# A change to a kernel

A Trainium2 kernel in raw Bass. Each change is traced through the code before it is run; then its result is given, and at the end why.

## The inputs

From the reference program:

~~~python
kernel_name = 'mk_decoder_postln_d1_seqx_r4_4fc5f6'
~~~

The reference program's inputs, by name, type and shape:

~~~text
x: float32 [2, 512, 1024]
ctx_4096: float32 [2, 1024, 1024]
L0_attn_wq: float32 [4096, 1024]
L0_attn_wk: float32 [1024, 1024]
L0_attn_wv: float32 [1024, 1024]
L0_attn_wo: float32 [1024, 4096]
L0_xattn_x1_scale: float32 [1]
L0_xattn_x1_zp: float32 [1]
L0_xattn_x2_scale: float32 [1]
L0_xattn_x2_zp: float32 [1]
L0_ffn_w_gate: float32 [2752, 1024]
L0_ffn_w_up: float32 [2752, 1024]
L0_ffn_w_down: float32 [1024, 2752]
~~~

## The kernel

This version passes the check below. Parts that the changes do not touch are left out, as marked.

~~~python
from contextlib import ExitStack
import concourse.bass as bass
from concourse import mybir
F32 = mybir.dt.float32
F32R = mybir.dt.float32r
BF16 = mybir.dt.bfloat16
U32 = mybir.dt.uint32
U8 = mybir.dt.uint8
I32 = mybir.dt.int32
ALU = mybir.AluOpType
ACT = mybir.ActivationFunctionType
AX_X = mybir.AxisListType.X
P = 128
BATCH, SEQ, DM = 2, 512, 1024
TOK = BATCH * SEQ
TILES = TOK // P
TPB = SEQ // P
DC = DM // P
HQ, HKV, HD = 32, 8, 128
GROUP = HQ // HKV
UNITS = GROUP * BATCH
KCTX = 1024
KC = KCTX // P
FFN = 2752
FC = -(-FFN // P)
REST = FFN - (FC - 1) * P
SAMPLE = 256
HALF = 512
NH = DM // HALF
SCALE = float(HD) ** -0.5
EPS = 1e-5
MASKED = -3.0e38
ROUND = 12582912.0
QMAX = 255.0
LOW_BY_POOL = 6
CENTRE = 128.0
PA11, PS2, PA12, PS3, PS1, PA22, PS4 = range(7)
PRODUCTS = (PA11, PS2, PA12, PS3, PS1, PA22, PS4)
FIRST_ORDER = (PA11, PS1, PA12, PS2, PS3, PA22, PS4)
# ... lines 40 to 50 stand in the diff
def wait(engine, semaphore, count):
    if not isinstance(count, int) or count > 0:
        engine.wait_ge(semaphore, count)
def build(nc, x_rows, x_cols, w_att, ctx_rows, x1_scale, x1_zp, x2_scale, x2_zp, w_gu, w_down, out):
    with ExitStack() as stack:
        def sem(name):
            return stack.enter_context(nc.semaphore(name))
        at = [(nc.sbuf_base + 63) // 64 * 64]
        def place(name, shape, dtype, offset=None):
            size = 4 if dtype in (F32, F32R, U32) else 2 if dtype == BF16 else 1
            for n in shape[1:]:
                size *= n
            if offset is None:
                offset = at[0]
                at[0] += (size + 63) // 64 * 64
            return nc.alloc_sbuf_tensor_at(name, shape, dtype, offset=offset)
        at_ident = at[0]
        ident = place("ident", [P, P], F32)
        ident_bf = place("ident_bf", [P, P], BF16)
        later = place("later", [P, P], F32)
        masked = place("masked", [P, P], F32)
        upto = place("upto", [P, P], F32)
        ones_bf = place("ones_bf", [P, P], BF16)
        prm = place("prm", [P, 24], F32)
        row_max = place("row_max", [P, 2, TPB], F32)
        exp_bias = place("exp_bias", [P, 2, TPB], F32)
        row_sum = place("row_sum", [P, 2, TPB], F32)
        row_inv = place("row_inv", [P, 2, TPB], F32)
        ln = place("ln", [P, 4, 24], F32)
        shift = place("shift", [P, 2, 1], F32)
        misfits = place("misfits", [P, 3], F32)
        misfit = place("misfit", [P, 1], BF16)
        general = place("general", [P, 1], I32)
        at_resid = at[0]
        xo_h, xo_l = [None] * 7, [None] * 7
        xo_at = [0] * 7
        for i in (PS1, PA22, PS3, PS2, PA12, PS4, PA11):
            xo_at[i] = at[0]
            xo_h[i] = place(f"xo_h{i}", [P, KH, SEQ], F32R)
            xo_l[i] = place(f"xo_l{i}", [P, KH, SEQ], F32R)
        at_k = at[0]
        k_h = [place("k_h0", [P, SEQ], F32R), None]
        k_l = [place("k_l0", [P, SEQ], F32R), None]
        v_h = [place("v_h0", [P, TPB, HD], F32R), None]
        v_l = [place("v_l0", [P, TPB, HD], F32R), None]
# ... lines 96 to 219 left out
        wp_kept = [sem("wp_kept0"), sem("wp_kept1")]
# ... lines 221 to 265 left out
        sizes_ready = sem("sizes_ready")
# ... lines 267 to 270 left out
        fu_checked = sem("fu_checked")
        fu_added = sem("fu_added")
        fu_kept = [sem("fu_kept0"), sem("fu_kept1")]
# ... lines 274 to 276 left out
        u_silu = sem("u_silu")
        u_product = sem("u_product")
        u_step = sem("u_step")
        u_sized = sem("u_sized")
        u_signed = sem("u_signed")
        u_stored = sem("u_stored")
# ... lines 283 to 321 left out
        def contexts(g, j, first, last):
            if not first and not last and j in (1, 3):
# ... lines 324 to 364 left out
        def x_arrived(engine, block, c):
            if block == X11:
                engine.wait_ge(x_part[block][c], 16)
            elif block == X12:
# ... lines 369 to 403 left out
        def is_down(s):
            return s >= EARLY_GU if s < EARLY else (s - EARLY) % UNITS >= 6
        def size_of(s):
            return 2 if is_down(s) else s % 2
        def tile_of(g, s, gu, dn, gu_lead=0, lead=0):
            if s < EARLY:
                return dn[FC - EARLY_D + s - EARLY_GU + lead] if is_down(s) else gu[FC - 1 + gu_lead, s]
            j = s - EARLY
# ... lines 412 to 414 left out
        def place_of(s):
            return s % 2 + (2 if s >= EARLY else 0)
        def unit_at(s):
            return f_down[place_of(s)] if is_down(s) else f_unit[place_of(s)]
        def early_tile(n, k):
            if n < UNITS_FROM or n >= UNITS_FROM + len(EARLY_STEPS) or k not in EARLY_STEPS[n - UNITS_FROM]:
                return None
            before = EARLY_STEPS[:n - UNITS_FROM]
            return sum(len(steps) for steps in before) + EARLY_STEPS[n - UNITS_FROM].index(k)
# ... lines 424 to 428 left out
        PAIRS = FC // 2
# ... lines 430 to 442 left out
        def _(sp):
# ... lines 444 to 458 left out
            def keep(n, i):
                if i == PS3:
                    sp.wait_ge(c1_done, copy_count(n, C_11))
                    sp.dma_start(quad_rows(n, 0, 0), c_1[:, :]).then_inc(c11_kept, 16)
                if i == PS1:
                    sp.wait_ge(sums_done, corner_count(n, C_22))
                    sp.dma_start(quad_rows(n, 1, 1), c_22[:, :]).then_inc(c22_kept, 16)
                if i == PA22:
                    sp.wait_ge(sums_done, corner_count(n, C_21))
                    sp.dma_start(quad_rows(n, 1, 0), c_3[:, :]).then_inc(c21_kept, 16)
                if i == PS4:
                    sp.wait_ge(sums_done, corner_count(n, C_12))
                    sp.dma_start(quad_rows(n, 0, 1), c_2[:, :]).then_inc(c12_kept, 16)
# ... lines 472 to 496 left out
            def keep_head(g, h, e, count):
                sp.wait_ge(wp_low, count)
                sp.dma_start(wo_high[g + 1, h], plain(wp_h[e][:, :])).then_inc(wp_kept[e], 16)
                sp.dma_start(wo_low[g + 1, h], plain(wp_l[e][:, :])).then_inc(wp_kept[e], 16)
            def load_tile(g, s):
                sp.dma_start(f_raw[place_of(s)][:, :], tile_of(g, s, w_gu, w_down)).then_inc(fr_loaded[s % 2], 16)
            def keep_tile(g, s):
                n = s if g is None else g * UNITS + (s - UNITS)
                sp.wait_ge(fu_checked, n + 1)
                unit = f_down[place_of(s)][:, :] if is_down(s) else plain(f_unit[place_of(s)][:, :])
                if g is None and not is_down(s):
                    joined = u_gu[FC - 1 + 10, 0].rearrange("p (c r) -> p c r", r=P)
                    sp.dma_start(joined[:, :, s * REST:(s + 1) * REST],
                                 unit.rearrange("p (c r) -> p c r", r=P)[:, :, 0:REST]).then_inc(fu_kept[s % 2], 16)
                    return
                sp.dma_start(tile_of(g, s, u_gu, u_dn, 10, 3), unit).then_inc(fu_kept[s % 2], 16)
            def tiles_slot(g, j, first, last):
                if first:
                    if j == UNITS - 1:
                        sp.wait_ge(prod_done, last_product(PS3))
                        load_tile(1, EARLY)
                    return
                if j > 0:
                    keep_tile(g, EARLY + j - 1)
                elif not (isinstance(g, int) and g == 1):
                    keep_tile(g - 1, EARLY + UNITS - 1)
                if j + 1 < UNITS:
                    load_tile(g, EARLY + j + 1)
                elif not last:
                    load_tile(g + 1, EARLY)
# ... lines 527 to 530 left out
            def slot(g, j, first, last):
                if not (last and j + 2 >= UNITS):
                    load_query(g, j + 2)
                if first and j < 6:
                    for event in SLOT_PRODUCTS[j]:
                        keep(*late_product(event))
# ... lines 537 to 544 left out
                if first and j in (4, 5):
# ... lines 546 to 548 left out
                if first and j == 7:
                    for i, source in ((S1, x1_scale), (Z1, x1_zp), (S2, x2_scale), (Z2, x2_zp)):
                        sp.dma_start(param(i), source.rearrange("(a b) -> a b", a=1).to_broadcast([P, 1])).then_inc(prm_loaded, 16)
                if not first and j in (0, 2):
                    if last:
                        for odd in range(2):
                            load_context(2 * (HKV - 2) + j + odd, odd)
                    else:
                        load_context(g * 2 + (j // 2 - 2), j // 2)
                tiles_slot(g, j, first, last)
            sp.dma_start(a_block(0, 0, 0), w_att[0, 0][:, 0:HALF]).then_inc(first_raw[0], 16)
            for block in (X11, X12, X21, X22):
                half, b = (block == X21 or block == X22), (block == X12 or block == X22)
                for c in range(KH):
                    part = {X11: c, X12: c // 2}.get(block, 0)
                    sp.dma_start(x_raw(block, c), x_cols[half * KH + c, :, b * SEQ:(b + 1) * SEQ]).then_inc(x_part[block][part], 16)
                if block == X11:
                    sp.dma_start(raw[0][:, 1, :], w_att[1, 0]).then_inc(first_raw[1], 16)
                if block == X12:
                    sp.dma_start(a_block(0, 0, 1), w_att[0, 0][:, HALF:DM]).then_inc(first_raw[2], 16)
            load_quad(1)
            load_quad(2)
            sp.wait_ge(c1_done, 1)
            sp.dma_start(quad_rows(0, 0, 0), c_1[:, :]).then_inc(c11_kept, 16)
            sp.wait_ge(c1_done, 2)
            sp.dma_start(quad_rows(0, 1, 0), c_3[:, :]).then_inc(c21_kept, 16)
            sp.wait_ge(c1_done, 3)
            sp.dma_start(quad_rows(0, 0, 1), c_2[:, :]).then_inc(c12_kept, 16)
            sp.wait_ge(c1_done, 4)
            sp.dma_start(quad_rows(0, 1, 1), c_22[:, :]).then_inc(c22_kept, 16)
            for n in range(1, QUADS - 2):
                if n == QUADS - 4:
                    wait_kept(12)
                    for e in range(2):
                        sp.wait_ge(wp_kept[e], 32 * HQ // 2)
                    load_key(0, 0)
                    load_query(0, 0)
                    load_value(0, 0)
                load_quad(n + 2)
                if n == QUADS - 3:
                    load_query(0, 1)
                head = 2 * (n - HEADS_FROM)
                if n == 1:
                    for e in range(2):
                        load_head(0, e, e, None)
                    for i, source in enumerate((w_gu[0, 0], w_gu[0, 1], w_down[0])):
                        sp.dma_start(sample[:, i, :], source[0:1, 0:SAMPLE].to_broadcast([P, SAMPLE])).then_inc(sample_loaded, 16)
                if n == UNITS_FROM:
                    for s in range(2):
# ... lines 598 to 608 stand in the diff
                        if head + 2 < HQ:
                            load_head((head + 2) // GROUP, (head + 2) % GROUP + e, e, None)
            keep_tile(None, EARLY - 1)
            for j in range(UNITS):
                slot(0, j, True, False)
            wait_kept(QUADS)
            for j in range(UNITS):
                slot(1, j, False, False)
            with sp.Fori(2, HKV - 1) as g:
                for j in range(UNITS):
                    slot(g, j, False, False)
            for j in range(UNITS):
                slot(HKV - 1, j, False, True)
            def load_units(c, k, before):
                if before is not None:
                    sp.wait_ge(u_done, before)
                for i in range(2):
                    sp.dma_start(plain(w_h[:, 2 * k + i, :]), u_gu[c + 10, i]).then_inc(u_loaded[k], 16)
            def load_down(c):
                sp.dma_start(d_unit[:, c, :], u_dn[c + 3]).then_inc(ud_loaded, 16)
            keep_tile(HKV - 1, EARLY + UNITS - 1)
            sp.wait_ge(wo_done, OUT_BLOCKS)
            for e in range(2):
                sp.wait_ge(fu_kept[e], 16 * U_TILES // 2)
            path = choose(sp)
            with sp.If(path == 0):
                for k in range(2):
                    load_units(k, k, None)
                sp.wait_ge(cross_done, TILES)
                sp.wait_ge(x1_columns, TILES)
                load_units(2, 0, 3)
                load_units(3, 1, 4)
                with sp.Fori(1, PAIRS - 2) as pair:
                    for k in range(2):
                        load_units(pair * 2 + (2 + k), k, pair * 4 + (2 + 2 * k))
                        load_down(pair * 2 + (k - 2))
                load_units(FC - 2, 0, (PAIRS - 2) * 4 + 2)
                load_down(FC - 6)
                sp.wait_ge(u_done, (PAIRS - 2) * 4 + 4)
                sp.dma_start(plain(w_h[:, 2, :]), u_gu[FC - 1 + 10, 0]).then_inc(u_loaded[1], 16)
                for c in range(FC - 5, FC - 1):
                    load_down(c)
                sp.dma_start(d_unit[P - REST:P, FC - 1, :], u_dn[FC - 1 + 3][0:REST, :]).then_inc(ud_loaded, 16)
                sp.dma_start(d_unit[0:P - REST, FC - 1, :], u_dn[FC - 1 + 3][REST:P, :]).then_inc(ud_loaded, 16)
# ... lines 653 to 679 left out
        def _(pe):
# ... lines 681 to 805 left out
            def slot_of(g, j, first, last):
                early = first and j < 6
                scores(g, j)
                if early:
                    for event in SLOT_PRODUCTS[j]:
# ... lines 811 to 813 left out
                if not first or j >= 2:
                    values(g, j - 2)
                if not first or j >= 1:
# ... lines 817 to 887 left out
            with pe.Fori(1, HQ // 4 + 1) as r:
# ... lines 889 to 891 left out
            for n in range(HQ // 2 + HEADS_FROM, QUADS - 2):
# ... lines 893 to 917 left out
            def joined_products(m):
                i, b = unit_of(m, True)
                pe.wait_ge(u_loaded[1], (PAIRS - 1) * 32 + 16)
                pe.wait_ge(u_product, (PAIRS - 1) * 4 + m - 3)
# ... lines 922 to 945 left out
            def unit_down(t, k, first):
                pe.wait_ge(lhs_ready, t + 1)
                if first:
                    pe.wait_ge(u_product, 2 * FC)
                for half in range(NH):
                    if not first:
# ... lines 952 to 988 left out
            with pe.If(path == 0):
# ... lines 990 to 1003 left out
                with pe.Fori(1, PAIRS - 1) as pair:
                    for m in range(4):
                        unit_products(pair, m, False)
                for m in range(4):
                    if m % 2 == 0:
                        unit_products(PAIRS - 1, m, True)
# ... lines 1010 to 1020 left out
            with pe.Else():
# ... lines 1022 to 1030 left out
                with pe.Fori(1, PAIRS) as pair:
# ... lines 1032 to 1043 left out
        def _(act):
# ... lines 1045 to 1089 left out
            def value_high(g, b):
                act.wait_ge(vt_done, g * BATCH + (b + 1))
                wait(act, pv_done, g * UNITS + (b - 1) * GROUP)
                act.activation(v_h[b][:, :, :], qt(turn_ps), ACT.Copy).then_inc(v_high, 1)
            def copy_current(g, j):
                n = g * UNITS + j
                act.wait_ge(scores_done, n + 1)
                wait(act, pt_done, n - 1)
                act.activation(prob[:, j % 2, 1:TPB, :], score_ps[:, 1:TPB, P:2 * P], ACT.Copy).then_inc(cur_copied, 1)
            def exponentials(g, j):
                par = j % 2
                act.wait_ge(bias_ready, g * UNITS + (j + 1))
                for a in range(TPB):
                    last = act.activation(prob[:, par, a, :], prob[:, par, a, :], ACT.Exp,
                                          bias=exp_bias[:, par, a:a + 1], scale=SCALE,
                                          accum_out=row_sum[:, par, a:a + 1])
                last.then_inc(exp_done, 1)
            def probs_high(g, j):
                n = g * UNITS + j
                act.wait_ge(pt_done, n + 1)
                wait(act, p_masked, n)
                act.activation(pt_h[:, :, :], qt(turn_ps), ACT.Copy).then_inc(p_high, 1)
            def sums_high(g, j):
                n = g * UNITS + j
                par, b, h = unit(j)
                act.wait_ge(pv_done, n + 1)
                if h == 0:
                    if isinstance(g, int) and g == 0:
                        act.wait_ge(prod_done, last_product((PA11, PS4)[b]))
                    else:
                        act.wait_ge(wo_done, g * 16 + (j // GROUP - 1) * 8)
                act.activation(o_h[b][:, h, :], o_ps, ACT.Copy).then_inc(o_high, 1)
            def head_high(n, e):
                act.wait_ge(wp_loaded[e], n * 16 + (16 - HEADS_FROM * 16))
                if isinstance(n, int):
                    if n == HEADS_FROM:
                        act.wait_ge(prod_done, 8)
                    else:
                        act.wait_ge(wp_kept[e], (n - HEADS_FROM) * 32)
                else:
                    act.wait_ge(wp_kept[e], n * 32 - HEADS_FROM * 32)
                act.activation(wp_h[e][:, :], wp_raw[e][:, :], ACT.Copy).then_inc(wp_high, 1)
            def make_tile(g, s):
                e = s % 2
# ... lines 1134 to 1139 stand in the diff
                act.activation(ctx_raw[:, odd, :], ctx_raw[:, odd, :], ACT.Relu,
                               bias=param(Z2), scale=param(R2)).then_inc(ctx_scaled, 1)
            def quantise_context(k, odd):
                act.wait_ge(ctx_rounded, k + 1)
                act.activation(ctx_q[:, k if isinstance(k, int) else bass.ds(k, 1), :], ctx_raw[:, odd, :], ACT.Identity,
                               bias=param(UNROUND)).then_inc(ctx_quant, 1)
            def slot_of(g, j, first, last):
                events = SLOT_PRODUCTS[j] if first and j < 6 else ()
                def late(event):
                    n, i = late_product(event)
                    behind(n, i, n + 1, (n + 1) // 2, (n + 1) % 2, n + 1 < QUADS)
                copy_current(g, j)
                if not (last and j == UNITS - 1):
                    query_high(g, j + 1)
                for k, odd, loads in contexts(g, j - 1, first, last):
                    quantise_context(k, odd)
                for event in events[:1]:
                    late(event)
                exponentials(g, j)
                for event in events[1:]:
# ... lines 1160 to 1165 stand in the diff
                    if first and j == 2:
                        act.wait_ge(w_low, block_count(QUADS - 2, PS4))
                    key_high(g, j // GROUP + 1)
                if j % GROUP == 0:
                    value_high(g, j // GROUP)
                for k, odd, loads in contexts(g, j, first, last):
                    act.wait_ge(prm_ready, 1)
                    scale_context(k, odd, loads)
                if not first:
                    make_tile(g, EARLY + j)
            plain_block(PA11, 0, 0, 0)
            for c in range(KH):
                x_split(X11, c)
            plain_block(PS1, 1, 0, 1)
            for c in range(KH):
                x_split(X12, c)
            plain_block(PA12, 0, 1, 2)
            plain_block(PA22, 1, 1, 1)
            for block in (X21, X22):
                for c in range(KH):
                    x_split(block, c)
            for c in range(KH):
                x_sum_split(PS1, c)
            block_high(1, 0, 1, PA11)
            plain_copy(0, 0, c_1)
            block_high(1, 0, 1, PS1)
            plain_copy(1, 7, c_3)
            plain_copy(2, 1, c_2)
            block_high(1, 0, 1, PA12)
            block_high(1, 0, 1, PS2)
            plain_copy(3, 6, c_22)
            for c in range(KH):
                x_sum_split(PS2, c)
            first_sum(1)
            block_high(1, 0, 1, PS3)
            for c in range(KH):
                x_sum_split(PS3, c)
            block_high(1, 0, 1, PA22)
            for c in range(KH):
                x_sum_split(PA22, c)
            block_high(1, 0, 1, PS4)
            block_high(2, 1, 0, PA11)
            for i in PRODUCTS[1:]:
                behind(1, i, 2, 1, 0, True)
            with act.Fori(1, HQ // 4 + 1) as r:
                for odd in range(2):
                    for i in PRODUCTS:
# ... lines 1213 to 1221 stand in the diff
                    if early_tile(n, k) is not None:
                        make_tile(None, early_tile(n, k))
            for n in range(QUADS - 4, QUADS - 2):
                for k, i in enumerate(PRODUCTS):
                    behind(n, i, n + 1, (n + 1) // 2, (n + 1) % 2, True)
                    if early_tile(n, k) is not None:
                        make_tile(None, early_tile(n, k))
# ... lines 1229 to 1237 stand in the diff
                for j in range(UNITS):
                    slot_of(g, j, False, False)
            for j in range(UNITS):
                slot_of(HKV - 1, j, False, True)
            def root(k, t):
                act.wait_ge(ln_var[k], t + 1)
                act.activation(ln_of(k, t)[:, 15:16], ln_of(k, t)[:, 14:15], ACT.Sqrt).then_inc(ln_root[k], 1)
            def normed(k, t):
                act.wait_ge(ln_scale[k], t + 1)
                act.activation(resid[:, t, :], resid[:, t, :], ACT.Identity, bias=ln_of(k, t)[:, 20:21],
                               scale=ln_of(k, t)[:, 19:20]).then_inc(ln_done[k], 1)
            def scale_rows(t):
                act.wait_ge(ln_done[0], t + 1)
                if t == 0:
                    act.wait_ge(misfit_row, 1)
                    for e in range(2):
                        act.wait_ge(fu_kept[e], 16 * U_TILES // 2)
                wait(act, x_quant, t - 1)
                act.activation(x_scaled[:, t % 2, :], resid[:, t, :], ACT.Relu,
                               bias=param(Z1), scale=param(R1)).then_inc(x_scaled_done, 1)
            def copy_turned(t):
                act.wait_ge(xq_turned, t + 1)
                wait(act, cross_done, t - 1)
                act.activation(x_qt[:, t % 2], bank(4).bitcast(BF16).rearrange("p (c q) -> p c q", c=DC),
                               ACT.Copy).then_inc(xq_ready, 1)
            def row_shift(t):
                act.wait_ge(rows_summed, t + 1)
                wait(act, x1_moved, t - 1)
                act.activation(shift[:, t % 2, :], bank(5)[:, 0:1], ACT.Copy, scale=param(NZ2S)).then_inc(shift_ready, 1)
            def columns_high(t):
                act.wait_ge(x2_turned, t + 1)
                if t == 0:
                    act.wait_ge(ctx_quant, BATCH * KC)
                act.activation(xt_h[:, :, t * P:(t + 1) * P], ps[:, 2:4, :].rearrange("p a (c q) -> p (a c) q", q=P),
                               ACT.Copy)
            def columns_whole(t):
                wait(act, x2_low, t)
                act.activation(x2_whole[:, :, :], ps[:, 2:4, :].rearrange("p a (c q) -> p (a c) q", q=P),
                               ACT.Copy).then_inc(x2_copied, 1)
            def slot(i):
                if 4 <= i < TILES + 4:
                    root(1, i - 4)
                if 1 <= i < TILES + 1:
                    normed(0, i - 1)
                if 5 <= i < TILES + 5:
                    columns_high(i - 5)
                if 3 <= i < TILES + 3:
                    row_shift(i - 3)
                if 1 <= i < TILES + 1:
                    scale_rows(i - 1)
                if 2 <= i < TILES + 2:
                    copy_turned(i - 2)
                if 5 <= i < TILES + 5:
                    columns_whole(i - 5)
                if i < TILES:
                    root(0, i)
                if 4 <= i < TILES + 4:
                    normed(1, i - 4)
            g = HKV - 1
            sums_high(g, 6)
            probs_high(g, 7)
            slot(0)
            sums_high(g, 7)
            for i in range(1, TILES + 5):
                slot(i)
            def unit_silu(pair, m, joined):
                n = pair * 4 + m
                act.wait_ge(u_done, n + 1)
                wait(act, u_product, n - 1)
                if isinstance(n, int) and n == 0:
                    act.wait_ge(x_quant, TILES)
                    act.wait_ge(xq_turned, TILES)
                if joined:
                    act.activation(u_act[P - REST:P, 1, :], bank(U_BANK[m])[0:REST, :], ACT.Silu,
                                   scale=param(SIZE_G128)[0:REST, :]).then_inc(u_silu, 1)
                    return
                act.activation(u_act[:, m % 2, :], bank(U_BANK[m]), ACT.Silu, scale=param(SIZE_G128)).then_inc(u_silu, 1)
            def unit_size(pair, m):
                act.wait_ge(u_product, pair * 4 + (m + 1))
                act.activation(u_size[:, m % 2, :], u_val[:, m % 2, :], ACT.Abs).then_inc(u_sized, 1)
            def unit_store(pair, m, by_batch):
                i, b = unit_of(m, by_batch)
# ... lines 1320 to 1341 stand in the diff
                               scale=-1.0).then_inc(lhs_ready, 1)
            def unit_out(t, half):
                n = t * NH + half
                act.wait_ge(y_done, n + 1)
                wait(act, y_added2, n - 1)
                values = bank(U_BANK[t % 2] + half)
                act.activation(y_size[:, half, :], values, ACT.Abs, scale=param(SIZE_D128))
                act.activation(y_sign[:, half, :], values, ACT.Sign).then_inc(y_read, 1)
            def gate_act(pair, m):
                n = pair * 4 + m
                act.wait_ge(gu_done, n + 1)
                wait(act, v_done, n - 1)
                act.activation(silu[:, m % 2, :], bank(2 * m), ACT.Silu, scale=1.0 / 128.0).then_inc(silu_done, 1)
                act.wait_ge(bounded, n + 1)
                i, b = m % 2, m // 2
                act.activation(inter[:, pair * 2 + i, b * SEQ:(b + 1) * SEQ], act_i[:, m % 2, :], ACT.Relu,
                               bias=param(TOP), scale=-1.0).then_inc(inter_done, 1)
            def gate_act_pair(pair, last):
                for m in range(4):
                    gate_act(pair, m)
                    if m >= 2 and not last:
                        for i in range(2):
                            act.wait_ge(f_loaded[i], pair * 32 + (32 + 16 * (m - 2) + 16))
                            act.activation(w_h[:, 2 * (m - 2) + i, :], w_raw[:, i, :], ACT.Copy).then_inc(f_high, 1)
            def down_high(part, c, i, slot, fresh):
                n = c + part * FC
                act.wait_ge(d_loaded[i], (c - i) * 8 + (part * FC * 8 + 16))
                if fresh and part == 0:
                    act.wait_ge(gu_done, 2 * FC - 1 + c // 2)
                elif fresh and c == 3:
                    act.wait_ge(down_done, TPB)
                elif fresh:
                    act.wait_ge(d_used, FC - 3 + c)
                else:
                    act.wait_ge(d_used, c + (part * (FC - 1) - 3))
                act.activation(w_h[:, slot, :], w_raw[:, i, :], ACT.Copy).then_inc(d_high, 1)
                if part == 0 and fresh:
                    act.wait_ge(inter_done, 2 * FC)
                act.activation(xt_h[:, slot, 0:SEQ], inter[:, c, part * SEQ:(part + 1) * SEQ], ACT.Identity,
                               bias=param(TOP128), scale=-128.0).then_inc(inter_ready, 1)
            def copy_left(part, t):
                act.wait_ge(down_done, part * TPB + t + 1)
                if part == 1 and t == 0:
                    act.wait_ge(g_done, TPB)
                act.activation(dn_v[:, t, 0:HALF], bank(t * NH), ACT.Copy).then_inc(dn_left, 1)
            def general_root(n):
                act.wait_ge(g_var, n + 1)
# ... lines 1389 to 1400 stand in the diff
                        root(2, t - 1)
                    unit_out(t, 1)
                    if t + 2 < TILES:
                        stage(t + 2)
                    if t > 0:
                        normed(2, t - 1)
                root(2, TILES - 1)
            with act.Else():
                act.wait_ge(wo_done, OUT_BLOCKS)
                for c in range(2):
                    for i in range(2):
                        act.wait_ge(f_loaded[i], c * 16 + 16)
                        act.activation(w_h[:, 2 * c + i, :], w_raw[:, i, :], ACT.Copy).then_inc(f_high, 1)
                gate_act_pair(0, False)
                with act.Fori(1, FC // 2 - 1) as pair:
                    gate_act_pair(pair, False)
                gate_act_pair(FC // 2 - 1, True)
                for part in range(2):
                    off = part * (FC % 4)
                    for c in range(4):
                        if part == 1 and c == 3:
                            for t in range(TPB):
                                copy_left(0, t)
                        down_high(part, c, c % 2, (c + off) % 4, True)
                    with act.Fori(0, DN_TURNS) as r:
                        for k in range(4):
                            down_high(part, r * 4 + (4 + k), k % 2, (k + off) % 4, False)
                        if part == 1:
                            general_root(r)
                    for c in range(FC - 2, FC):
                        down_high(part, c, c % 2, (c + off) % 4, False)
                for t in range(TPB):
                    copy_left(1, t)
                for t in range(TPB):
                    general_root(TPB + t)
        @block.gpsimd
        def _(pool):
            pool.memset(ident[:, :], 0.0).then_inc(consts, 1)
            pool.memset(later[:, :], 1.0).then_inc(consts, 1)
            pool.memset(ones_bf[:, :], 1.0).then_inc(consts, 1)
            pool.memset(masked[:, :], 0.0).then_inc(consts, 1)
            pool.memset(upto[:, :], 1.0).then_inc(consts, 1)
            pool.wait_ge(consts, 5)
            pool.affine_select(out=ident[:, :], in_=ident[:, :], compare_op=ALU.not_equal, fill=1.0, base=0,
# ... lines 1445 to 1489 left out
            def slot_of(g, j, first, last):
                events = SLOT_PRODUCTS[j] if first and j < 6 else ()
# ... lines 1492 to 1497 left out
                if not first or j >= 1:
# ... lines 1499 to 1509 left out
            with pool.Fori(1, HQ // 4 + 1) as r:
# ... lines 1511 to 1515 left out
            for n in range(HQ // 2 + HEADS_FROM, QUADS - 4):
# ... lines 1517 to 1571 left out
            with pool.If(path != 0):
                pool.wait_ge(cross_done, TILES)
                with pool.Fori(0, PAIRS) as pair:
# ... lines 1575 to 1586 left out
        def _(dve):
# ... lines 1588 to 1698 left out
            def find_sizes():
# ... lines 1700 to 1708 left out
                dve.tensor_scalar(param(SIZE_D128), param(SIZE_D), 128.0, None, ALU.mult).then_inc(sizes_ready, 1)
            def add_misfits(n, s):
                dve.wait_ge(fu_checked, n + 1)
                wait(dve, fu_added, n)
                dve.tensor_tensor(misfits[:, 0:1], misfits[:, 0:1], misfits[:, 1 + s % 2:2 + s % 2], ALU.add).then_inc(fu_added, 1)
            def check_tile(g, s):
# ... lines 1715 to 1720 left out
                dve.scalar_tensor_tensor(out=raw, in0=unit, scalar=param(SIZE_G + size_of(s)), in1=raw, op0=ALU.mult,
                                         op1=ALU.not_equal, accum_out=misfits[:, 1 + s % 2:2 + s % 2]).then_inc(fu_checked, 1)
# ... lines 1723 to 1726 left out
            def slot_of(g, j, first, last):
                events = SLOT_PRODUCTS[j] if first and j < 6 else ()
# ... lines 1729 to 1736 left out
                if not first and j > 0:
                    check_tile(g, EARLY + j - 1)
# ... lines 1739 to 1741 left out
                if not first or j >= 2:
                    sums_low(g, j - 2)
                if not first or j >= 1:
# ... lines 1745 to 1749 left out
                if not first and j == UNITS - 1:
                    check_tile(g, EARLY + j)
                for k, odd, loads in contexts(g, j, first, last):
# ... lines 1753 to 1778 left out
            with dve.Fori(1, HQ // 4 + 1) as r:
# ... lines 1780 to 1789 left out
            check_tile(None, EARLY - 1)
# ... lines 1791 to 1885 left out
                        add_half(i + 2, half)
                    if half == 0:
                        ln_link(0, i - 1, 4)
                ln_link(1, i - 4, 0)
                if i < TILES:
                    dve.wait_ge(y_added, TILE_ADDED[i])
                ln_half(0, i, 0)
                ln_link(1, i - 4, 1)
                ln_half(0, i, 1)
                ln_link(1, i - 4, 2)
                ln_variance(0, i)
                ln_link(1, i - 4, 3)
                ln_link(1, i - 4, 4)
                if 1 <= i < TILES + 1:
                    round_rows(i - 1)
                if LOW_BY_POOL + 5 <= i < TILES + 5:
                    columns_low(i - 5)
            dve.wait_ge(fu_checked, U_TILES)
            dve.wait_ge(fu_added, U_TILES - 1)
            dve.tensor_reduce(misfit[:, :], misfits[:, :], AX_X, ALU.max).then_inc(misfit_row, 1)
            g = HKV - 1
            for half in range(NH):
                add_half(2, half)
            sums_low(g, 6)
            probs_low(g, 7)
            context_sums(0)
            slot(0)
            for half in range(NH):
                add_half(3, half)
            sums_low(g, 7)
            for i in range(1, 4):
                slot(i)
            for i in range(4, TILES + 5):
                slot(i)
            def size(dst, value):
                return dve.scalar_tensor_tensor(out=dst, in0=value, scalar=-1.0, in1=value, op0=ALU.mult, op1=ALU.max)
            def rounded_up(dst, rounded, sizes):
                return dve.scalar_tensor_tensor(out=dst, in0=rounded, scalar=ROUND, in1=sizes, op0=ALU.subtract, op1=ALU.is_gt)
            def integer_part(dst, rounded, up):
                return dve.scalar_tensor_tensor(out=dst, in0=rounded, scalar=ROUND, in1=up, op0=ALU.subtract, op1=ALU.subtract)
            def with_sign(dst, sizes, signed):
                return dve.scalar_tensor_tensor(out=dst.bitcast(U32), in0=signed.bitcast(U32), scalar=0x80000000,
                                                in1=sizes.bitcast(U32), op0=ALU.bitwise_and, op1=ALU.bitwise_or)
            def unit_product(pair, m, joined):
                n = pair * 4 + m
                dve.wait_ge(u_silu, n + 1)
                if joined:
                    dve.scalar_tensor_tensor(out=u_val[P - REST:P, 1, :], in0=bank(U_BANK[m])[REST:P, :],
                                             scalar=param(SIZE_U)[REST:P, :], in1=u_act[P - REST:P, 1, :],
                                             op0=ALU.mult, op1=ALU.mult).then_inc(u_product, 1)
                    return
                dve.scalar_tensor_tensor(out=u_val[:, m % 2, :], in0=bank(U_BANK[m] + 1), scalar=param(SIZE_U),
                                         in1=u_act[:, m % 2, :], op0=ALU.mult, op1=ALU.mult).then_inc(u_product, 1)
            def unit_truncate(pair, m):
                n = pair * 4 + m
                sizes = u_size[:, m % 2, :]
                def then(k, instruction):
                    instruction.then_inc(u_step, 1)
                    dve.wait_ge(u_step, n * U_STEPS + k)
                dve.wait_ge(u_sized, n + 1)
                then(1, dve.tensor_scalar(u_round[:, :], sizes, 128.0, ROUND, ALU.min, ALU.add))
                then(2, rounded_up(sizes, u_round[:, :], sizes))
                then(3, integer_part(sizes, u_round[:, :], sizes))
                with_sign(sizes, sizes, u_val[:, m % 2, :]).then_inc(u_signed, 1)
            def unit_pair(pair, first, last):
                for m in range(4):
                    unit_product(pair, m, last and m % 2 == 1)
                    if m > 0 and not (last and m == 2):
                        unit_truncate(pair, m - 1)
                    if m == 0 and not first:
                        unit_truncate(pair - 1, 3)
                    if last and m == 1:
                        unit_truncate(pair, 1)
            Y_STEPS = 4
            def unit_finish(t, half):
                n = t * NH + half
                cols = slice(half * HALF, (half + 1) * HALF)
                sizes, rounded, whole = y_size[:, half, :], y_round[:, half, :], y_int[:, half, :]
                def then(k, instruction):
                    instruction.then_inc(y_step, 1)
                    if half == 0:
                        ln_link(2, t - 1, k - 1)
                    dve.wait_ge(y_step, n * Y_STEPS + k)
                dve.wait_ge(y_read, n + 1)
                then(1, dve.tensor_scalar(rounded, sizes, 128.0, ROUND, ALU.min, ALU.add))
                then(2, rounded_up(whole, rounded, sizes))
                then(3, integer_part(whole, rounded, whole))
                then(4, dve.tensor_tensor(whole, whole, y_sign[:, half, :], ALU.mult))
                dve.scalar_tensor_tensor(out=resid[:, t, cols], in0=whole, scalar=127.0, in1=resid[:, t, cols],
                                         op0=ALU.min, op1=ALU.add).then_inc(y_added2, 1)
                if half == 0:
                    ln_link(2, t - 1, Y_STEPS)
                dve.wait_ge(y_added2, n + 1)
                ln_half(2, t, half)
# ... lines 1980 to 2030 left out
            with dve.If(path == 0):
                unit_pair(0, True, False)
                with dve.Fori(1, PAIRS - 1) as pair:
                    unit_pair(pair, False, False)
                unit_pair(PAIRS - 1, False, True)
                unit_truncate(PAIRS - 1, 3)
# ... lines 2037 to 2094 left out
~~~

## The check

Each version is built for the chip and then run in the instruction-level simulator with its race detector on. The run must end, and the outputs must be finite and agree with the reference within bounds. A version can fail by a data race, a semaphore race, a deadlock, NaN or inf, wrong values, a read of memory that it has not written, or a refusal by the build. The simulator fills memory that was never written with NaN and refuses most reads of bytes that still belong to an earlier tile.

## Change 1, to the kernel above

~~~diff
--- before.py
+++ after.py
@@ -40,11 +40,11 @@
 OPENS = (PA11, PS2, PS1, PA22)
 QUADS = (HQ + 2 * HKV) // 2
 KH = DC // 2
-SLOT_PRODUCTS = ((0, 1, 2), (3, 4, 5), (6, 7, 8), (9, 10, 11), (12,), (13,))
+SLOT_PRODUCTS = ((0, 1, 2), (3, 4), (5, 6, 7), (8, 9), (10, 11), (12, 13))
 PLAIN_BLOCKS = (PA11, PS1, PA12, PA22)
 HEADS_FROM = 2
 UNITS_FROM = HQ // 2 + HEADS_FROM
-EARLY_STEPS = (0, 3, 6), (2, 5), (1, 4), (0, 3, 6)
+EARLY_STEPS = (2, 5), (1, 4), (0, 3, 6), (2, 4, 6)
 EARLY_GU, EARLY_D = 2, 8
 EARLY = EARLY_GU + EARLY_D
 U_TILES = 3 * FC
@@ -598,11 +598,11 @@
                         load_tile(None, s)
                 for k, i in enumerate(PRODUCTS):
                     s = early_tile(n, k)
+                    keep(n, i)
                     if s is not None and s >= 1:
                         keep_tile(None, s - 1)
                         if s + 1 < EARLY:
                             load_tile(None, s + 1)
-                    keep(n, i)
                     if 0 <= head < HQ and i in (PS3, PS4):
                         e = int(i == PS4)
                         keep_head(head // GROUP, head % GROUP + e, e, head + e + 1)
@@ -1134,6 +1134,9 @@
                 n = s // 2 if g is None else g * (UNITS // 2) + (s // 2 - UNITS // 2)
                 act.wait_ge(fr_loaded[e], n * 16 + 16)
                 wait(act, fu_kept[e], n * 16)
+                if s == 0:
+                    act.wait_ge(sizes_ready, 1)
+                    act.wait_ge(wp_kept[1], 16 * HQ)
                 act.activation(unit_at(s)[:, :], f_raw[place_of(s)][:, :], ACT.Copy, scale=param(INV_G + size_of(s))).then_inc(fu_made, 1)
             def scale_context(k, odd, loads):
                 act.wait_ge(ctx_loaded[odd], loads * 16)
@@ -1160,6 +1163,9 @@
                     late(event)
                 if not first or j >= 2:
                     sums_high(g, j - 2)
+                if first and j == 1:
+                    act.wait_ge(fu_checked, EARLY)
+                    act.wait_ge(fu_kept[1], 16 * EARLY // 2)
                 if not first or j >= 1:
                     probs_high(g, j - 1)
                 if j % GROUP == 2 and not (last and j > GROUP):
@@ -1213,9 +1219,6 @@
                         behind(r * 2 + odd, i, r * 2 + (odd + 1), r + odd, 1 - odd, True)
                         if i in (PS2, PA22):
                             head_high(r * 2 + odd, int(i == PA22))
-            act.wait_ge(sizes_ready, 1)
-            for e in range(2):
-                act.wait_ge(wp_kept[e], 16 * HQ)
             for n in range(UNITS_FROM, QUADS - 4):
                 for k, i in enumerate(PRODUCTS):
                     behind(n, i, n + 1, (n + 1) // 2, (n + 1) % 2, True)
@@ -1229,9 +1232,7 @@
                 if n == QUADS - 4:
                     key_high(0, 0)
                     query_high(0, 0)
-            act.wait_ge(fu_checked, EARLY)
-            for e in range(2):
-                act.wait_ge(fu_kept[e], 16 * EARLY // 2)
+            act.wait_ge(fu_kept[0], 16 * EARLY // 2)
             for j in range(UNITS):
                 slot_of(0, j, True, False)
             with act.Fori(1, HKV - 1) as g:
@@ -1320,22 +1321,37 @@
                 act.wait_ge(u_signed, pair * 4 + (m + 1))
                 act.activation(inter[:, pair * 2 + i, b * SEQ:(b + 1) * SEQ], u_size[:, m % 2, :], ACT.Relu,
                                bias=param(TOP), scale=-1.0).then_inc(u_stored, 1)
-            def unit_pair(pair, first, last):
+            def unit_pair(pair, first):
                 for m in range(4):
-                    unit_silu(pair, m, last and m % 2 == 1)
+                    unit_silu(pair, m, False)
                     unit_size(pair, m)
-                    if m > 0 and not (last and m == 2):
-                        unit_store(pair, m - 1, first or last)
-                    if m == 0 and not first:
+                    if m > 0:
+                        unit_store(pair, m - 1, first)
+                    elif not first:
                         unit_store(pair - 1, 3, False)
-                    if last and m == 1:
-                        unit_store(pair, 1, True)
-                        stage(0)
+            def last_pair():
+                pair = PAIRS - 1
+                unit_silu(pair, 0, False)
+                unit_size(pair, 0)
+                unit_silu(pair, 1, True)
+                unit_store(pair - 1, 3, False)
+                unit_size(pair, 1)
+                unit_store(pair, 0, True)
+                unit_store(pair, 1, True)
+                stage(0)
+                unit_silu(pair, 2, False)
+                unit_size(pair, 2)
+                unit_silu(pair, 3, True)
+                unit_size(pair, 3)
+                stage(1)
+                unit_store(pair, 2, True)
+                unit_store(pair, 3, True)
             def stage(t):
                 if t == 0:
                     act.wait_ge(u_stored, 2 * FC - 2)
                 if t == 1:
                     act.wait_ge(u_done, 2 * FC)
+                if t == TPB:
                     act.wait_ge(u_stored, 2 * FC)
                 wait(act, y_done, (t - 1) * NH)
                 act.activation(lhs[t % 2][:, :, :], inter[:, :, t * P:(t + 1) * P], ACT.Identity, bias=param(TOP),
@@ -1389,12 +1405,10 @@
                 act.activation(ln[:, 0, 15:16], ln[:, 0, 14:15], ACT.Sqrt).then_inc(g_root, 1)
             path = choose(act)
             with act.If(path == 0):
-                unit_pair(0, True, False)
+                unit_pair(0, True)
                 with act.Fori(1, PAIRS - 1) as pair:
-                    unit_pair(pair, False, False)
-                unit_pair(PAIRS - 1, False, True)
-                unit_store(PAIRS - 1, 3, True)
-                stage(1)
+                    unit_pair(pair, False)
+                last_pair()
                 for t in range(TILES):
                     unit_out(t, 0)
                     if t > 0:
~~~

### Trace

1. The hunks in order.
- `SLOT_PRODUCTS` regroups events 0..13 over six slots. `EARLY_STEPS` moves nine of the ten early tiles.
- sp: `keep(n, i)` goes ahead of `keep_tile`/`load_tile` (semaphores `c1_done`, `sums_done`, `fu_checked`, `fu_kept`, `fr_loaded`).
- ACT `make_tile`: tile 0 now waits `sizes_ready` and `wp_kept[1]`.
- ACT `slot_of`: slot 1 of group 0 gains waits on `fu_checked` and `fu_kept[1]`.
- ACT: the waits on `sizes_ready` and both `wp_kept` before quad 18 go.
- ACT: the waits on `fu_checked` and `fu_kept[1]` before slot 0 go, `fu_kept[0]` stays.
- ACT: `unit_pair` loses `last`. `last_pair` is new. `stage` moves its `u_stored >= 2*FC` wait from t 1 to t 4.
- The path-0 body calls these.

2. Constants. FC = 22, REST = 64, PAIRS = 11, QUADS = 24, UNITS_FROM = 18, EARLY = 10, UNITS = 8. The new `SLOT_PRODUCTS` is 3+2+3+2+2+2 = 14 events, still ascending, each once. `EARLY_STEPS` is 2+2+3+3 = 10 over quads 18, 19, 20, 21, and ACT calls `early_tile` for 18..19 and 20..21. Tiles fall at (18,2), (18,5), (19,1), (19,4), (20,0), (20,3), (20,6), (21,2), (21,4), (21,6). All ten are made.

3. Can sp stall in a ring after the swap? At (18,5), s = 1: `keep(18, PA22)` waits `sums_done`, then `keep_tile(None, 0)` waits `fu_checked >= 1`, then `load_tile(None, 2)`. Tile 0 was loaded at the start of quad 18, and ACT makes it at (18,2). Middle, (20,0), s = 4: sp waits `fu_checked >= 4`. Tile 3 was made at (19,4) from a load issued at (19,1). Last, (21,6), s = 9: sp waits `fu_checked >= 9`, and tile 8 was made at (21,4). ACT's own `wait(act, fu_kept[e], n * 16)` for s = 9 is `fu_kept[1] >= 64`, four odd tiles, the last being tile 7 kept at (21,4). Each wait looks back at an earlier step. The DVE loop positions are left out, so its side of this rests on the shared `early_tile`.

4. Does a shared load semaphore get two loads in flight? `fr_loaded[0]` gets tile 0 at quad 18 and tile 2 at (18,5), after `fu_checked >= 1`, hence after tile 0's load landed. The same holds for the odd parity. This matters because the Trainium skill's DMA page warns that two DMAs sharing a semaphore can fill each other's count, and here they do not overlap.

5. Tile 0's new waits. Heads run n = 2..17, 16 per parity, each adding 32, so `wp_kept[1]` ends at 512 = `16 * HQ`, reachable before (18,2). `param(INV_G + ...)` is first read by ACT in `make_tile` for s = 0, after `sizes_ready`. Later tiles follow on the same queue. Where DVE calls `find_sizes` is left out, but the old wait stood before quad 18.

6. Is `wp_kept[0]` still needed? The last even head is kept at (17, PS3), the last odd one at (17, PS4). Issue order alone is not completion order. ACT's last wait on the even one is `wp_kept[0] >= 480` in `head_high`, so the final 32 are not awaited by ACT. If `f_unit[0]`, `f_unit[1]` or `f_down` lie over `wp_h[0]` or `wp_l[0]`, their order rests on `wp_kept[1]` alone. The placements are in the lines left out, so it stays open. The load of `f_raw` at quad 18 shows no `wp_kept` wait either. Keys and queries stay covered: sp waits both at quad 20 before `load_key`.

7. Slot 0 without `fu_kept[1]`. ACT writes `prob[:, 0, ...]`, the query of unit 1, `v_h[0]`. In slot 1 it writes `prob[:, 1, ...]` and another query before `fu_checked >= 10` and `fu_kept[1] >= 80`, and `probs_high(0, 0)` writes `pt_h` after them. `v_h[0]` is placed without an `offset`. The storage of `prob`, queries and `pt_h` is not printed. The tile still in flight is tile 9 from `f_down[1]`. The split protects `pt_h` and later buffers against it, and the rest cannot be settled. Reachability: sp issues `keep_tile(None, EARLY - 1)` before its slots, and DVE runs `check_tile(None, EARLY - 1)` before its own, so slot 1 cannot hang on them.

8. Regrouped products. Assuming quads 22 and 23 in `PRODUCTS` order, `sums_high(0, 0)` in slot 2 waits for the last PA11, event 7, which sits in slot 2's (5, 6, 7) on PE, while ACT serves events 5, 6, 7 before `sums_high`. `sums_high(0, 4)` in slot 6 waits for the last PS4, event 13, in slot 5. `key_high(0, 1)` wants `w_low` for quad 22, produced behind quad 21. sp's `keep` of event 5 is now in slot 2, behind `load_query(0, 4)`. The next event to write `c_3` is event 10, slot 4. No printed wait looks ahead. The mapping and several slot lines are left out.

9. `last_pair` counts, pair = 10, units 40..43. Entering, 39 stores are issued. `unit_silu(10, 1)` waits `u_done >= 42` and `u_product >= 40`. PE's joined product for m = 1 waits `u_product >= 38` and the load which sp gates on `u_done >= 40`. No wait on `u_stored` is printed there, so moving this silu ahead of `unit_store(9, 3)` closes no ring. It writes `u_act[64:128, 1, :]`, whose reader, product 39, is covered by the wait for 40.

10. Does `u_size[:, 1]` get overwritten too soon? `unit_store(9, 3)` precedes `unit_size(10, 1)`, `unit_store(10, 1)` precedes `unit_size(10, 3)`, and `unit_store(10, 0)` precedes `unit_size(10, 2)`. ScalarE is strict FIFO by the skill's TensorE page. DVE runs product 40, truncate 39, product 41, truncates 40 and 41, product 42, product 43, truncates 42 and 43. ACT gives silu 42, size 42, silu 43, size 43, then stores. Every DVE wait is met by an earlier ACT step.

11. Does `stage` read unfinished values? `stage(0)` waits `u_stored >= 42`: 40 + units 40 and 41, which are batch 0 of both tiles. Tiles 1..3 read columns 128..511, batch 0 again. Stores 42 and 43 write columns 512..1023. `stage(4)`, called at t = 2, waits 44, and both stores have been issued. `stage(5..7)` follow it on the queue. The values are whole.

12. Does `stage(1)` write `lhs[1]` over something live? It keeps `u_done >= 44`, the completion of every unit matmul. DVE may still be truncating 42 and 43 in `u_size`, `u_round`. `lhs[0]` is already written while those are live; `lhs[1]`'s place is not printed. PE's `unit_down` with `first` set waits `u_product >= 44`, so its reuse of the `U_BANK` banks follows every silu and product read. `unit_out(0, 0)` is queued after store 43.

13. `unit_pair` in the loop: `unit_store(pair, m - 1, first)` equals the former `first or last` with `last` false. Pair 0's unit 3 is stored from pair 1, as before.

14. Weighing. Every printed count is reachable, and no printed buffer is reused early. The riskiest new access is `make_tile` for tile 0 into `f_unit[0]` with only `wp_kept[1]` awaited. `lhs[1]` comes next. If anything breaks, a data race is likeliest. The choice of single parities fits the layout without a printed contradiction, so a pass is forecast.

Verdict before the run: it passes the check (chance of passing: 66 in 100).

### Result

The version failed with a data race.

~~~text
RaceCondition: Single-core race (core 0)
WRITE(u_val_179) without proper synchronization with prior op READ(u_val_179) which is DVE instruction #1442, but this WRITE is only synchronized with DVE instructions through #1441.
Prior Instruction I-10125 : DVE TensorScalarPtr wait:S[u_step]>=120 out=[dt.uint32@u_size_180_set+512:[[1024, 128], [1, 512]]] in=[dt.uint32@u_val_179_set+512:[[1024, 128], [1, 512]], 2147483648, dt.uint32@u_size_180_set+512:[[1024, 128], [1, 512]]] op0=AluOpType.bitwise_and reverse0=False op1=AluOpType.bitwise_or reverse1=False apply_transpose=False is_tensor_scalar_addr=False is_scalar_tensor_tensor=True is_tensor_tensor_scan=False negate_second_output=False  update:S[u_signed]++1
Current Instruction I-10127 : DVE TensorScalarPtr wait:S[u_silu]>=42 out=[dt.float32@u_val_179_set+66048:[[1024, 64], [1, 512]]] in=[dt.float32@ps_set+264192:[[4096, 64], [1, 512]], dt.float32@prm_55_set+1547:[[24, 64], [1, 1]], dt.float32@u_act_178_set+66048:[[1024, 64], [1, 512]]] op0=AluOpType.mult reverse0=False op1=AluOpType.mult reverse1=False apply_transpose=False is_tensor_scalar_addr=False is_scalar_tensor_tensor=True is_tensor_tensor_scan=False negate_second_output=False  update:S[u_product]++1
~~~

## Trying a fix

The message names two DVE accesses. I-10125 is `with_sign` of unit 39: it reads `u_val[:, 1, :]`, is DVE #1442 and raises `u_signed` to 40. I-10127 is joined product 41, which writes `u_val[64:128, 1, :]` and waits only `u_silu >= 42`; DVE queue order does not count as completion. Before, ACT ran `unit_store(9, 3)`, which waits `u_signed >= 40`, ahead of silu 41, so `u_silu >= 42` carried that completion. `last_pair` put silu 41 first. The same swap opens a second gap: size 41 overwrites `u_size[:, 1]`, which store 39 reads, while its `u_product >= 42` leads back only to silu 41. Restoring store 39 before silu 41 supplies both orders; a `u_signed` wait on DVE would supply only the first.

~~~diff
--- before.py
+++ after.py
@@ -1334,6 +1334,6 @@
                 unit_silu(pair, 0, False)
                 unit_size(pair, 0)
+                unit_store(pair - 1, 3, False)
                 unit_silu(pair, 1, True)
-                unit_store(pair - 1, 3, False)
                 unit_size(pair, 1)
                 unit_store(pair, 0, True)
~~~

Silu 41 now follows store 39 and its wait for `u_signed >= 40`, so both product 41 and size 41 inherit the missing orders. Units 42 and 43 already have stores 40 and 41 before their silus. Store 39 waits only on truncate 39, which needs size 39, so no ring closes. The remaining risk is the later `u_stored >= 44` wait: if `y_size`, `y_sign` or `lhs[1]` shares storage with buffers of stores 42 and 43, a race may show. Their places are left out. Chance of passing: 83 in 100.

The patched version passed the check.

The pass confirms that the restored order removes the reported race and leaves nothing else the check reports; it was not run on a chip. It does not prove the `u_size` gap separately, since no run reported it. The patch cures the fault and gives up only silu 41's lead over store 39. A `u_signed` wait in the joined product and an ACT wait on `u_stored` before size 41 would keep that lead.

## Why change 1 failed

The rule comes from the message: a DVE access is ordered after an earlier DVE access only as far as a wait or an explicit drain proves its completion, and queue order is no such proof. Before the change the proof went through ACT: its wait in store 39 stood ahead of the silu whose count the product awaits. ACT's own reuse of `u_size[:, 1, :]` rested on the same order.

On a chip the reported pair looks harmless. Product 41 reads PSUM and writes SBUF from partition 64, while the preceding accesses start at 0, so the Trainium skill's VectorE page, in what it calls a model, makes it a held instruction that starts after all earlier ones finish. Not run on a chip.

The trace in hindsight. Step 9 went wrong first. It asked of the moved silu only whether it "closes no ring" and whether `u_act` was free, and never asked what `u_silu` 42 used to prove to DVE. Step 10 wrote out "product 40, truncate 39, product 41" but followed only `u_size`, not the reuse of `u_val`.

Step 10 is also unsound in its own subject: from "`unit_store(9, 3)` precedes `unit_size(10, 1)`" and strict FIFO it took queue order for completion. The other two pairs in step 10 do hold, because silu 42 and silu 43 still follow stores 40 and 41. Step 14's summary "no printed buffer is reused early" repeats the error.

The printed `unit_product`, `unit_truncate` and the removed `unit_pair` order showed this. The open suspicions of steps 6, 7 and 12 concern lines that the patched version keeps, and its run reported none of them.

To carry over. When a change moves an incrementing instruction ahead of one that waits, list every consumer of that semaphore, and whatever waits in turn on those consumers, and ask which earlier read or write, on any engine, was ordered only through the old sequence. Do this for each ping-pong buffer (`u_val`, `u_size`, `u_act`), with queue order counted as no proof of completion.
